# A change to a kernel

A Trainium2 kernel in raw Bass. Each change is traced through the code before it is run; then its result is given, and at the end why.

## The inputs

From the reference program:

~~~python
kernel_name = 'mk_adaln_attn_ffn_d1_seqx_r4_608ff7'
~~~

The reference program's inputs, by name, type and shape:

~~~text
x: float32 [64, 64, 512]
itok_B_0_7: int32 [64]
itok_B_0_6: int32 [64]
L0_cond_weights: float32 [8, 64, 64]
L0_attn_Wq: float32 [512, 2048]
L0_attn_Wk: float32 [512, 2048]
L0_attn_Wv: float32 [512, 2048]
L0_attn_Wb: float32 [512, 16]
L0_attn_bb: float32 [16]
L0_attn_Wg: float32 [512, 2048]
L0_attn_Wo: float32 [2048, 512]
L0_attn_qconv_w: float32 [2048, 4]
L0_attn_qconv_b: float32 [2048]
L0_attn_kconv_w: float32 [2048, 4]
L0_attn_kconv_b: float32 [2048]
L0_attn_qn_w: float32 [128]
L0_attn_qn_b: float32 [128]
L0_attn_kn_w: float32 [128]
L0_attn_kn_b: float32 [128]
L0_cond2_W: float32 [512, 512]
L0_cond2_A: float32 [8, 16, 512]
L0_cond2_Bm: float32 [8, 512, 16]
L0_cond2_scalings: float32 [8]
L0_ffn_weight: float32 [512, 512]
L0_ffn_bias: float32 [512]
~~~

## The kernel

This version passes the check below. Parts that the changes do not touch are left out, as marked.

~~~python
from contextlib import ExitStack
import concourse.bass as bass
from concourse import mybir
F32 = mybir.dt.float32
F32R = mybir.dt.float32r
BF16 = mybir.dt.bfloat16
I32 = mybir.dt.int32
ALU = mybir.AluOpType
ACT = mybir.ActivationFunctionType
AX = mybir.AxisListType
P = 128
LN_EPS = 1e-5
FFN_EPS = 1e-8
QB = 127.0
ROUND = 1.5 * 2.0**23
SPLIT_ORDER = [("o", 0), ("o", 1), ("o", 2), ("o", 3), ("q", 1), ("k", 1), ("g", 1), ("v", 0), ("v", 1),
# ... lines 17 to 23 stand in the diff
    H = Wb.shape[1]
    DK = Wq.shape[1] // H
    KC = D // P
    TOK = B * L
    GROUP = 1024
    HALF = 512
    GROUPS = TOK // GROUP
    TILES = GROUP // P
    HT = HALF // P
    ROWS = GROUP // L
    HROWS = HALF // L
    SET = 4
    SETS = H // SET
    UNITS = SET * 2
# ... lines 38 to 45 left out
               for n, w in (("q", Wq), ("k", Wk), ("g", Wg))}
    wv_parts = Wv.rearrange("(k p) (s c) -> s k p c", p=P, s=SETS)
# ... lines 48 to 53 stand in the diff
            return ctx.enter_context(nc.sbuf_tensor(name, shape, dt))
        def bank(name):
# ... lines 56 to 60 left out
        og_hi, og_lo = sb("og_hi", [P, SET, GROUP], F32R), sb("og_lo", [P, SET, GROUP], F32R)
        acc = sb("acc", [P, TILES, D])
        w_hi = {n: sb(f"w{n}_hi", [P, KC, P], F32R) for n in "qkg"}
        w_lo = {n: sb(f"w{n}_lo", [P, KC, P], F32R) for n in "qkg"}
# ... lines 65 to 72 stand in the diff
        ident_bf = sb("ident_bf", [P, P], BF16)
# ... lines 74 to 80 stand in the diff
        bb_col = sb("bb_col", [H, 1])
        ad_scale = sb("ad_scale", [P, B])
        subj_row = sb("subj_row", [1, B], I32)
        cond_pair = sb("cond_pair", [P, TILES, P])
        beta_tok = sb("beta_tok", [P, TILES, H])
# ... lines 86 to 127 stand in the diff
            return (g * SETS + s) * n + (k + begins_at.get(name, 0))
        def of_group(name, g, n, k):
            return g * n + (k + begins_at.get(name, 0))
# ... lines 131 to 150 left out
            eng.sem_inc(S["passed"], 1)
# ... lines 152 to 156 left out
        def _(sp):
# ... lines 158 to 167 left out
            for i, (cw, cb) in enumerate(((qconv_w, qconv_b), (kconv_w, kconv_b))):
                for s in range(SETS):
                    sp.dma_start(conv_tab[:, s, i, :, 0:4], cw.rearrange("(s j p) t -> s p j t", s=SETS, p=P)[s]
                                 ).then_inc(S["setup_in"], 16)
                    sp.dma_start(conv_tab[:, s, i, :, 4:5], cb.rearrange("(s j p o) -> s p j o", s=SETS, p=P, o=1)[s]
                                 ).then_inc(S["setup_in"], 16)
            for n, w, b in (("q", qn_w, qn_b), ("k", kn_w, kn_b)):
# ... lines 175 to 181 stand in the diff
            sp.dma_start(v[:, 3, 64:65], scalings.rearrange("(n o u) -> n o u", o=1, u=1).broadcast_to([NAD, RANK, 1])
                         ).then_inc(S["setup_in"], 16)
            sp.wait_ge(S["setup_ev"], 4)
            for t in range(KC):
                sp.dma_start(w2t_rows[t * P:(t + 1) * P, :], og_src[:, t, :]).then_inc(S["w2t_out"], 16)
            sp.wait_ge(S["setup_act"], 4)
# ... lines 188 to 198 stand in the diff
                sp.dma_start(raw_slot(name, c), set_src(name, j, 0)).then_inc(S[f"raw_in{c % RAW_SLOTS}"], 16)
            with sp.Fori(0, GROUPS) as g:
                sp.wait_ge(S["pv"], of_set("pv", g, 0, UNITS, 0))
# ... lines 202 to 211 left out
                for u in range(2):
                    sp.wait_ge(S["keep_done"], of_group("keep_done", g, 4, 2 * u + 2))
                    sp.dma_start(keep_rows[:, bass.ds(g * GROUP + u * HALF, HALF)], r["qk"[u]][0:H, :]
                                 ).then_inc(S["keep_out"], 16)
                with sp.Fori(0, SETS) as s:
                    nxt = (s + 1) % SETS
# ... lines 218 to 223 stand in the diff
                    load_keep(0)
                    load_keep(1)
                    for c, (name, j) in enumerate(SPLIT_ORDER):
                        if c in (4, 7, 9, 12, 14, 16):
                            load_keep({4: 2, 7: 3, 9: 4, 12: 5, 14: 6, 16: 7}[c])
                        ahead = name == "v" or j == 0 and name in "qkg"
                        sp.wait_ge(S["w_split"], block_no(g, s, c - RAW_SLOTS + 1))
                        sp.dma_start(raw_slot(name, NFIRST + c), set_src(name, j, nxt if ahead else s)
                                     ).then_inc(S[f"raw_in{(NFIRST + c) % RAW_SLOTS}"], 16)
                for c in range(KC):
# ... lines 234 to 239 stand in the diff
            for i in range(2):
                sp.wait_ge(S[f"out_done{i}"], 16 * GROUPS * TILES // 2)
        @block.gpsimd
        def _(pool):
# ... lines 244 to 270 left out
            with pool.Fori(0, GROUPS) as g:
                with pool.Fori(0, SETS) as s:
# ... lines 273 to 278 left out
                    def split_next(first, last):
                        for c in range(first, last):
# ... lines 281 to 286 left out
                            else:
                                used = 2 * j if j else UNITS
# ... lines 289 to 294 stand in the diff
                            nc.gpsimd.tensor_scalar(r[x_][:], r[x_][:], ln[x_][:, 2:3], ln[x_][:, 1:2],
                                                    ALU.mult, ALU.add).then_inc(S[f"aff_{x_}"], 1)
# ... lines 297 to 315 stand in the diff
                    split("o", c, block_no(g, SETS, c + 1), NFIRST + c, slot_loads(g, SETS, c))
                for i in range(TILES):
                    pool.wait_ge(S["scaled"], of_group("scaled", g, TILES, i + 1))
                    t = gt[i % 2]
                    nc.gpsimd.tensor_tensor(t[:], t[:], bias_b[:], ALU.add).then_inc(S["out_ready"], 1)
                    pool.wait_ge(S["out_ready"], of_group("out_ready", g, TILES, i + 1))
                    nc.gpsimd.tensor_tensor(t[:], t[:], acc[:, i, :], ALU.add).then_inc(S["bias_added"], 1)
        @block.vector
        def _(dve):
            raise_own(dve, "dve")
            count = [0]
            def step(ins):
                count[0] += 1
                ins.then_inc(S["setup_dve"], 1)
                dve.wait_ge(S["setup_dve"], count[0])
# ... lines 331 to 352 left out
            for t in range(KC):
                f = acc[:, KC + t, :]
                step(V.tensor_scalar(f, f, st[:, 6, t:t + 1], ROUND, ALU.mult, ALU.add))
            for t in range(KC):
# ... lines 357 to 371 stand in the diff
            dve.wait_ge(S["setup_pe"], 10)
            for t in range(KC):
                V.tensor_copy(tern[:, :, t * P:(t + 1) * P],
                              h_banks[t][:].bitcast(BF16)[:, 0:D].rearrange("p (k c) -> p k c", k=KC)
# ... lines 376 to 378 left out
            with dve.Fori(0, GROUPS) as g:
# ... lines 380 to 383 left out
                for u in range(2):
                    dve.wait_ge(S["beta_done"], of_group("beta_done", g, 2, u + 1))
                    row = r["qk"[u]][0:H, :]
                    V.tensor_scalar(row, y["qk"[u]][0:H, :], -1.0, 1.0, ALU.mult, ALU.add).then_inc(S["keep_done"], 1)
                    dve.wait_ge(S["keep_done"], of_group("keep_done", g, 4, 2 * u + 1))
                    V.memset(rows8(row)[:, :, 0:1], 0.0).then_inc(S["keep_done"], 1)
                dve.wait_ge(S["beta_t"], of_group("beta_t", g, 1, 1))
                V.tensor_copy(beta_tok[:].rearrange("p i h -> p (i h)"), m0[:, 0:TILES * H]).then_inc(S["beta_tok_done"], 1)
                with dve.Fori(0, SETS) as s:
# ... lines 393 to 407 stand in the diff
                        yy, pp = rows8(y[x_][:]), rows8(pj[x_][:])
                        for k in range(1, 4):
# ... lines 410 to 418 left out
                    def evacuate_v(i):
                        dve.wait_ge(S["v_mm"], of_set("v_mm", g, s, TILES, i + 1))
                        if i == 0:
                            dve.wait_ge(S["pv"], of_set("pv", g, s, UNITS, 0))
                            dve.wait_ge(S["beta_tok_done"], of_group("beta_tok_done", g, 1, 1))
                        bt = beta_tok[:, i, bass.ds(s * SET, SET)].rearrange("p (h o) -> p h o", o=1).broadcast_to([P, SET, P])
                        V.tensor_tensor(v[:, i, :].rearrange("p (h c) -> p h c", h=SET),
                                        gen[i % 2][:].rearrange("p (h c) -> p h c", h=SET), bt, ALU.mult
                                        ).then_inc(S["v_ev"], 1)
                    def weigh(n):
                        dve.wait_ge(S["scores"], of_set("scores", g, s, UNITS, n + 1))
# ... lines 430 to 436 stand in the diff
                        dve.wait_ge(S["gated"], of_set("gated", g, s, UNITS, n + 1))
                        V.tensor_tensor(t[:], m1[:], t[:], ALU.mult).then_inc(S["og_done"], 1)
                        dve.wait_ge(S["og_done"], of_set("og_done", g, s, UNITS, n + 1))
                        V.tensor_copy(hi, t[:]).then_inc(S["oghi_done"], 1)
                        dve.wait_ge(S["oghi_done"], of_set("oghi_done", g, s, UNITS, n + 1))
                        V.tensor_tensor(lo, t[:], hi.bitcast(F32), ALU.subtract).then_inc(S["oglo_done"], 1)
                    def scan(n):
                        dve.wait_ge(S[f"keep_in{n % 2}"], of_set(f"keep_in{n % 2}", g, s, UNITS // 2 * 16, 16 * (n // 2 + 1)))
                        dve.wait_ge(S["pv"], of_set("pv", g, s, UNITS, n))
                        V.tensor_tensor_scan(decay[:], keep[:, n % 2, :], ident4[:].rearrange("p a b -> p (a b)"),
                                             0.0, ALU.mult, ALU.add).then_inc(S["scanned"], 1)
                    def accumulate(i):
                        dve.wait_ge(S["o_mm"], of_set("o_mm", g, s, TILES, i + 1))
                        if i == 0:
                            dve.wait_ge(S["acc_in"], of_group("acc_in", g, 16 * TILES, 16 * TILES))
# ... lines 452 to 459 stand in the diff
                        silu_lo("k", n)
# ... lines 461 to 473 stand in the diff
                    for i in range(HT, TILES):
                        accumulate(i)
# ... lines 476 to 491 left out
                def quantize(u):
# ... lines 493 to 515 left out
                    for i in range(HT):
                        no = HT * u + i
                        a = r["q"] if i % 2 else r["k"]
                        V.tensor_scalar(a[:], h_banks[i][:], st[:, 7, i:i + 1], QB, ALU.mult, ALU.min).then_inc(S["qa"], 1)
                        dve.wait_ge(S["qa"], of_group("qa", g, TILES, no + 1))
                        V.tensor_scalar(a[:], a[:], -QB, ROUND, ALU.max, ALU.add).then_inc(S["qb"], 1)
# ... lines 522 to 537 stand in the diff
                quantize(0)
                scale_out(0)
# ... lines 540 to 543 left out
        def _(act):
            raise_own(act, "act")
            A = nc.scalar
# ... lines 547 to 550 left out
            with act.Fori(0, GROUPS) as g:
# ... lines 552 to 555 left out
                for u in range(2):
                    act.wait_ge(S["z_mm"], of_group("z_mm", g, 2, u + 1))
                    A.activation(y["qk"[u]][0:H, :], h_banks[2 + u][0:H, :], ACT.Sigmoid, bias=bb_col[:]
                                 ).then_inc(S["beta_done"], 1)
                with act.Fori(0, SETS) as s:
# ... lines 561 to 577 stand in the diff
                                     bias=conv[:, i, j, 4:5]).then_inc(S[f"tap0_{x_}"], 1)
                    def silus(x_, n):
                        act.wait_ge(S[f"tap_{x_}"], of_set(f"tap_{x_}", g, s, UNITS * 3, 3 * n + 3))
                        A.activation(s_hi[x_][:], y[x_][:], ACT.Silu).then_inc(S[f"shi_{x_}"], 1)
                        act.wait_ge(S[f"shi_{x_}"], of_set(f"shi_{x_}", g, s, UNITS, n + 1))
# ... lines 583 to 604 stand in the diff
                    for i in range(HT * u, HT * u + HT):
                        act.wait_ge(S["x2_t"], of_group("x2_t", g, TILES, i + 1))
                        A.activation(og_hi[:, :, i * P:(i + 1) * P], gen[i % 2][:].rearrange("p (k c) -> p k c", k=KC),
# ... lines 608 to 619 left out
                def turned(u):
                    for i in range(HT):
                        no = HT * u + i
# ... lines 623 to 630 stand in the diff
                turned(0)
                row_stats(1)
                turned(1)
        @block.tensor
        def _(pe):
            raise_own(pe, "pe")
            T = nc.tensor
            def three(psum, pairs, start=True, stop=True):
                last = None
                for n, (lh, ll, rh, rl) in enumerate(pairs):
                    for m, (a, b) in enumerate(((lh, rh), (lh, rl), (ll, rh))):
                        last = T.matmul(psum, a, b, start=start and n == 0 and m == 0,
                                        stop=stop and n == len(pairs) - 1 and m == 2)
                return last
            pe.wait_ge(S["setup_in"], 16 * SETUP_LOADS)
            pe.wait_ge(S["setup_dve"], 7)
            for k in range(KC):
# ... lines 648 to 651 left out
                for t in range(KC):
                    mm = T.transpose(gen[k % 2][:, t * P:(t + 1) * P], acc[:, t, k * P:(k + 1) * P], ident[:])
                mm.then_inc(S["setup_pe"], 1)
            for k in range(KC):
                mm = T.transpose(m0[:, k * P:(k + 1) * P], v[:, 0, k * P:(k + 1) * P], ident[:])
            mm.then_inc(S["setup_pe"], 1)
            for k in range(KC):
                mm = T.transpose(m1[:, k * P:(k + 1) * P], v[:, 1, k * P:(k + 1) * P], ident[:])
# ... lines 660 to 666 stand in the diff
                mm.then_inc(S["setup_pe"], 1)
            pe.wait_ge(S["setup_ev"], 8)
            pe.wait_ge(S["setup_dve"], SETUP_DVE)
            with pe.Fori(0, GROUPS) as g:
                pe.wait_ge(S["cond_in"], of_group("cond_in", g, 16 * ROWS, 16 * ROWS))
                pe.wait_ge(S["xqt_ev"], of_group("xqt_ev", g, TILES, 0))
                for i in range(TILES):
# ... lines 674 to 676 left out
                    for k in range(KC):
                        mm = T.matmul(gen[i % 2][:, k * P:(k + 1) * P], v[:, i, k * P:(k + 1) * P],
# ... lines 679 to 686 left out
                for u in range(2):
# ... lines 688 to 691 left out
                    for i in range(HT):
                        no = HT * u + i
                        mm = T.transpose(m0[:, no * H:(no + 1) * H], y["qk"[u]][0:H, i * P:(i + 1) * P],
                                         ident[0:H, 0:H])
                mm.then_inc(S["beta_t"], 1)
                with pe.Fori(0, SETS) as s:
                    def variance(n):
# ... lines 699 to 709 stand in the diff
                            c = SPLIT_ORDER.index((x_, j)) + 1 if j else {"q": -2, "k": -1, "g": 0}[x_]
                            pe.wait_ge(S["w_split"], block_no(g, s, c))
                        if x_ == "q":
                            pe.wait_ge(S["gated"], of_set("gated", g, s, UNITS, n))
                        elif x_ == "k":
                            pe.wait_ge(S["tap_k"], of_set("tap_k", g, s, UNITS * 3, 3 * n))
                        else:
                            pe.wait_ge(S["tap_q"], of_set("tap_q", g, s, UNITS * 3, 3 * n + 3))
                        three(pj[x_][:], [(w_hi[x_][:, k, :], w_lo[x_][:, k, :], ht_hi[:, k, cols], ht_lo[:, k, cols])
                                          for k in range(KC)]).then_inc(S[f"proj_{x_}"], 1)
                    def values(i):
                        if i == 0:
                            pe.wait_ge(S["w_split"], block_no(g, s, -3))
                        if i < 2:
                            pe.wait_ge(S["acc_done"], of_set("acc_done", g, s, TILES, 0))
                        else:
                            pe.wait_ge(S["v_ev"], of_set("v_ev", g, s, TILES, i - 1))
                        cols = slice(i * P, (i + 1) * P)
                        three(gen[i % 2][:], [(ht_hi[:, k, cols], ht_lo[:, k, cols], w_hi["v"][:, k, :], w_lo["v"][:, k, :])
# ... lines 729 to 735 stand in the diff
                        T.matmul(cen[x_][:], center[:], s_lo[x_][:], start=False, stop=True).then_inc(S[f"cen_{x_}"], 1)
# ... lines 737 to 748 stand in the diff
                            mm = T.matmul(m1[:, cols], v[:, HT * (n % 2) + i, (n // 2) * P:(n // 2 + 1) * P],
                                          decay[:, cols], start=True, stop=True)
                        mm.then_inc(S["pv"], 1)
                    def project_out(i):
                        if i == 0:
                            pe.wait_ge(S["w_split"], block_no(g, s, 4))
                        if i % HT == 0:
                            pe.wait_ge(S["oglo_done"], of_set("oglo_done", g, s, UNITS, UNITS - 1 + i // HT))
                        if i < 2:
                            pe.wait_ge(S["v_ev"], of_set("v_ev", g, s, TILES, TILES))
                        else:
                            pe.wait_ge(S["acc_done"], of_set("acc_done", g, s, TILES, i - 1))
                        cols = slice(i * P, (i + 1) * P)
# ... lines 762 to 784 stand in the diff
                    for i in range(HT, TILES):
                        project_out(i)
                def turn_x2(u):
                    for i in range(HT * u, HT * u + HT):
# ... lines 789 to 792 left out
                        for k in range(KC):
                            mm = T.transpose(gen[i % 2][:, k * P:(k + 1) * P], acc[:, i, k * P:(k + 1) * P], ident[:])
                        mm.then_inc(S["x2_t"], 1)
# ... lines 796 to 802 stand in the diff
                def dense(u):
                    if u == 0:
                        pe.wait_ge(S["w_split"], block_no(g, SETS, KC))
                        pe.wait_ge(S["gated"], of_set("gated", g, SETS, UNITS, 0))
                    for i in range(HT):
# ... lines 808 to 810 left out
                        cols = slice(u * HALF + i * P, u * HALF + (i + 1) * P)
# ... lines 812 to 814 left out
                    for i in range(HT):
                        cols = slice(i * P, (i + 1) * P)
                        three(h_banks[i][:], [(s_hi["q"][:, cols], s_lo["q"][:, cols], b_hi[:], b_lo[:])],
                              start=False).then_inc(S["h_mm"], 1)
                def ffn(u):
                    def turn(i):
                        no = HT * u + i
                        pe.wait_ge(S["quant"], of_group("quant", g, TILES, no + 1))
                        pe.wait_ge(S["x2_lo"], of_group("x2_lo", g, TILES, TILES))
                        if no >= 2:
# ... lines 825 to 831 stand in the diff
                        pe.wait_ge(S["xqt_ev"], of_group("xqt_ev", g, TILES, no + 1))
# ... lines 833 to 839 stand in the diff
                    for i in range(HT):
# ... lines 841 to 873 left out
~~~

## The check

Each version is built for the chip and then run in the instruction-level simulator with its race detector on. The run must end, and the outputs must be finite and agree with the reference within bounds. A version can fail by a data race, a semaphore race, a deadlock, NaN or inf, wrong values, a read of memory that it has not written, or a refusal by the build. The simulator fills memory that was never written with NaN and refuses most reads of bytes that still belong to an earlier tile. The race detector takes semaphore waits and drains, with what follows from them, as order. Queue order serves between TensorE's matmuls and transposes, except in the row-tile case below; on another engine it does not order a compute instruction's write after an earlier compute instruction's read, whatever the distance. It also counts as data races, when nothing orders them, two engines on one PSUM bank and 32-partition quadrant, reads included; two matmuls from different row tiles of one tiling mode into one bank and quadrant; and two Pool instructions in which different Q7 cores both read or both write the same 16 partitions, the cores being counted from each operand's start partition. A wait on an engine's compute instruction covers its earlier compute instructions. Most reads of SBUF or PSUM bytes last written under another tensor's name are refused, padding included.

## Change 1, to the kernel above

~~~diff
--- before.py
+++ after.py
@@ -17,7 +17,7 @@
                ("q", 2), ("k", 2), ("g", 2), ("v", 2), ("v", 3), ("q", 3), ("k", 3), ("g", 3),
                ("q", 0), ("k", 0), ("g", 0)]
 FIRST_BLOCKS = [("v", 0), ("v", 1), ("v", 2), ("v", 3), ("q", 0), ("k", 0), ("g", 0)]
-RAW_SLOTS = 4
+RAW_SLOTS = 2
 def adaln_attn_ffn(nc, x, subjects, adapters, cond_w, Wq, Wk, Wv, Wb, bb, Wg, Wo, qconv_w, qconv_b,
                    kconv_w, kconv_b, qn_w, qn_b, kn_w, kn_b, W2, A2, B2, scalings, ffn_w, ffn_b, out):
     B, L, D = x.shape
@@ -48,6 +48,7 @@
     wo_rows = Wo.rearrange("(s j p) d -> s j p d", s=SETS, j=SET)
     keep_rows = nc.dram_tensor("keep_rows", [H, TOK], F32).ap()
     w2t_rows = nc.dram_tensor("w2t_rows", [D, D], F32).ap()
+    lora_parts = nc.dram_tensor("lora_parts", [4, P, D], F32).ap()
     gamma_row = nc.dram_tensor("gamma_row", [D], F32).ap()
     with ExitStack() as ctx:
         def sb(name, shape, dt=F32):
@@ -65,8 +66,6 @@
         w_hi["v"], w_lo["v"] = sb("wv_hi", [P, KC, D], F32R), sb("wv_lo", [P, KC, D], F32R)
         w_hi["o"], w_lo["o"] = sb("wo_hi", [P, SET, D], F32R), sb("wo_lo", [P, SET, D], F32R)
         raw = sb("raw", [P, RAW_SLOTS, D])
-        a_hi, a_lo = sb("a_hi", [P, KC, P], F32R), sb("a_lo", [P, KC, P], F32R)
-        b_hi, b_lo = sb("b_hi", [P, D], F32R), sb("b_lo", [P, D], F32R)
         wb_hi, wb_lo = sb("wb_hi", [P, KC, P], F32R), sb("wb_lo", [P, KC, P], F32R)
         tern = sb("tern", [P, KC, D], BF16)
         ident = sb("ident", [P, P])
@@ -74,7 +73,6 @@
         ident4 = sb("ident4", [P, HT, P])
         center = sb("center", [P, P], F32R)
         mean = sb("mean", [P, P], F32R)
-        gamma_b, bias_b = sb("gamma_b", [P, D]), sb("bias_b", [P, D])
         conv_tab = sb("conv_tab", [P, SETS, 2, SET, 5])
         conv = sb("conv", [P, 2, SET, 5])
         ln = {"q": sb("ln_q", [P, 3]), "k": sb("ln_k", [P, 3])}
@@ -86,42 +84,49 @@
         y = {n: sb(f"y_{n}", [P, HALF]) for n in "qk"}
         s_hi = {n: sb(f"s_hi_{n}", [P, HALF], F32R) for n in "qk"}
         s_lo = {n: sb(f"s_lo_{n}", [P, HALF], F32R) for n in "qk"}
+        c_ = {n: sb(f"c_{n}", [P, HALF]) for n in "qk"}
+        sq_hi = {n: sb(f"sq_hi_{n}", [P, HALF], F32R) for n in "qk"}
+        sq_lo = {n: sb(f"sq_lo_{n}", [P, HALF], F32R) for n in "qk"}
         r = {n: sb(f"r_{n}", [P, HALF]) for n in "qk"}
+        t_ = {n: sb(f"t_{n}", [P, HALF]) for n in "qk"}
         keep = sb("keep", [P, 2, HALF])
         decay = sb("decay", [P, HALF])
-        gt = [sb("gt0", [P, HALF]), sb("gt1", [P, HALF])]
-        xq = sb("xq", [P, 2, D], BF16)
-        xqt = sb("xqt", [P, 2, KC, P], BF16)
+        gt = [sb(f"gt{i}", [P, HALF]) for i in range(3)]
+        gamma_b, bias_b = c_["q"], c_["k"]
+        a_hi, a_lo = (t[:].rearrange("p (k c) -> p k c", k=KC) for t in (sq_hi["q"], sq_lo["q"]))
+        b_hi, b_lo = sq_hi["k"], sq_lo["k"]
+        xq = [decay[:, :].bitcast(BF16)[:, i * D:(i + 1) * D] for i in range(2)]
+        xqt = [keep[:, i, :].bitcast(BF16)[:, 0:D] for i in range(2)]
         st = sb("st", [P, 12, HT])
         og_src = v[:, 4:8, :]
         eps_ln = sb("eps_ln", [P, 1])
-        SETUP_LOADS = 2 * KC + 1 + KC + 4 * SETS + 4 + 1 + 1 + 1 + 2
+        SETUP_LOADS = 2 * KC + 1 + KC + 4 * SETS + 4 + 1 + 1 + 2
         SETUP_DVE = 33
         pj = {"q": bank("pj_q"), "k": bank("pj_k")}
         pj["g"] = pj["q"]
         cen = {"q": bank("cen_q"), "k": bank("cen_k")}
+        var = cen
         m0, m1 = bank("m0"), bank("m1")
-        var = {"q": m0, "k": m1}
         gen = [bank("gen0"), bank("gen1")]
         h_banks = [pj["q"], pj["k"], cen["q"], cen["k"]]
-        names = """passed setup_in wb_in gamma_out gamma_in w2t_out setup_pool setup_dve setup_act setup_pe setup_ev
-            x_in cond_in acc_in keep_out raw_in0 raw_in1 raw_in2 raw_in3
+        names = """passed setup_in wb_in gamma_out lora_out lora_in rows_in w2t_out setup_pool setup_dve setup_act setup_pe setup_ev
+            x_in cond_in acc_in keep_out raw_in0 raw_in1
             keep_in0 keep_in1 out_done0 out_done1
             conv_ready w_hi_done w_split aff_q aff_k sqlo_q sqlo_k bias_added out_ready
             ht_mm ht_hi_done ht_lo_done z_mm beta_done keep_done beta_t beta_tok_done
             proj_q proj_k proj_g cen_q cen_k var_q var_k scores pv v_mm o_mm
-            tap0_q tap0_k shi_q shi_k silu_q silu_k sqhi_q sqhi_k sq_q sq_k rs_q rs_k r2_q r2_k gated
+            tap0_q tap0_k shi_q shi_k silu_q silu_k sqhi_q sqhi_k sq_q sq_k cc_q cc_k rs_q rs_k r2_q r2_k gated
             tap_q tap_k slo_q slo_k t2_q t2_k u_q u_k n_q n_k v_ev scanned weighed og_done oghi_done
             oglo_done acc_done
             x2_t x2_hi x2_lo xa_mm xam xam_hi xam_lo w2_mm h_mm ssq absmax small seed quant qa qb xq_t xqt_ev
             ffn_mm scaled""".split()
         S = {n: sem(n) for n in names}
         RAISED = {
-            "pe": ["ht_mm", "pv", "h_mm", "o_mm"],
+            "pe": ["ht_mm", "pv", "h_mm", "o_mm", "ffn_mm"],
             "dve": ["quant", "scaled", "tap_q", "tap_k", "acc_done", "scanned", "oglo_done", "weighed", "og_done",
-                    "u_q", "u_k", "n_q", "n_k"],
+                    "t2_q", "t2_k", "slo_q", "slo_k", "n_q"],
             "act": ["xqt_ev", "gated"],
-            "pool": ["bias_added"],
+            "pool": ["bias_added", "n_k", "sqlo_q", "sqlo_k"],
         }
         begins_at = {name: 1 for group in RAISED.values() for name in group}
         def of_set(name, g, s, n, k):
@@ -175,7 +180,6 @@
                 sp.dma_start(ln[n][:, 0:1], w.rearrange("(p o) -> p o", o=1)).then_inc(S["setup_in"], 16)
                 sp.dma_start(ln[n][:, 1:2], b.rearrange("(p o) -> p o", o=1)).then_inc(S["setup_in"], 16)
             sp.dma_start(bb_col[:], bb.rearrange("(p o) -> p o", o=1)).then_inc(S["setup_in"], 16)
-            sp.dma_start(bias_b[:], ffn_b.rearrange("(o d) -> o d", o=1).broadcast_to([P, D])).then_inc(S["setup_in"], 16)
             sp.dma_start(subj_row[:], subjects.rearrange("(o b) -> o b", o=1)).then_inc(S["setup_in"], 16)
             sp.dma_start(v[:, 3, 0:B].bitcast(I32), adapters.rearrange("(o b) -> o b", o=1).broadcast_to([P, B])
                          ).then_inc(S["setup_in"], 16)
@@ -188,11 +192,13 @@
             sp.wait_ge(S["setup_dve"], 15)
             sp.dma_start(gamma_row.rearrange("(t p) -> p t", p=P), st[:, 1, :]).then_inc(S["gamma_out"], 16)
             sp.wait_ge(S["gamma_out"], 16)
-            sp.dma_start(gamma_b[:], gamma_row.rearrange("(o d) -> o d", o=1).broadcast_to([P, D])).then_inc(S["gamma_in"], 16)
             sp.wait_ge(S["w2t_out"], 16 * KC)
             sp.wait_ge(S["setup_pe"], 10)
             sp.wait_ge(S["setup_dve"], SETUP_DVE)
             sp.wait_ge(S["setup_ev"], 8)
+            for i, t in enumerate((sq_hi["q"], sq_lo["q"], sq_hi["k"], sq_lo["k"])):
+                sp.dma_start(lora_parts[i], t[:].bitcast(F32)).then_inc(S["lora_out"], 16)
+            sp.wait_ge(S["lora_out"], 64)
             for c, (name, j) in enumerate(FIRST_BLOCKS):
                 if c >= RAW_SLOTS:
                     sp.wait_ge(S["w_split"], c - RAW_SLOTS + 1)
@@ -218,6 +224,7 @@
                     def load_keep(n):
                         sp.wait_ge(S["scanned"], of_set("scanned", g, s, UNITS, max(n - 1, 0)))
                         if n == 0:
+                            sp.wait_ge(S["ffn_mm"], of_group("ffn_mm", g, TILES, 0))
                             sp.wait_ge(S["keep_out"], of_group("keep_out", g, 32, 32))
                         row = keep_rows[bass.ds(s * SET + n // 2, 1), bass.ds(g * GROUP + (n % 2) * HALF, HALF)]
                         sp.dma_start(keep[:, n % 2, :], row.broadcast_to([P, HALF])).then_inc(S[f"keep_in{n % 2}"], 16)
@@ -234,6 +241,13 @@
                     sp.wait_ge(S["w_split"], block_no(g, SETS, c - RAW_SLOTS + 1))
                     sp.dma_start(raw_slot("o", NFIRST + c), w2t_rows[c * P:(c + 1) * P, :]
                                  ).then_inc(S[f"raw_in{(NFIRST + c) % RAW_SLOTS}"], 16)
+                for i, t in enumerate((sq_hi["q"], sq_lo["q"], sq_hi["k"], sq_lo["k"])):
+                    n = "qk"[i // 2]
+                    sp.wait_ge(S[f"var_{n}"], of_set(f"var_{n}", g, SETS, UNITS, 0))
+                    sp.dma_start(t[:].bitcast(F32), lora_parts[i]).then_inc(S["lora_in"], 16)
+                for n, (t, row) in {"q": (gamma_b, gamma_row), "k": (bias_b, ffn_b)}.items():
+                    sp.wait_ge(S[f"n_{n}"], of_set(f"n_{n}", g, SETS, UNITS, 0))
+                    sp.dma_start(t[:], row.rearrange("(o d) -> o d", o=1).broadcast_to([P, D])).then_inc(S["rows_in"], 16)
                 for i in range(TILES):
                     sp.wait_ge(S["bias_added"], of_group("bias_added", g, TILES, i + 1))
                     sp.dma_start(out_rows[g, i], gt[i % 2][:]).then_inc(S[f"out_done{i % 2}"], 16)
@@ -289,6 +303,8 @@
                                 pool.wait_ge(S[f"proj_{name}"], of_set(f"proj_{name}", g, s, UNITS, used))
                             split(name, j, block_no(g, s, c + 1), NFIRST + c, slot_loads(g, s, c))
                     def affine(n):
+                        pool.wait_ge(S["u_k"], of_set("u_k", g, s, UNITS, n + 1))
+                        nc.gpsimd.tensor_tensor(r["k"][:], c_["k"][:], r["k"][:], ALU.mult).then_inc(S["n_k"], 1)
                         for x_ in "qk":
                             pool.wait_ge(S[f"n_{x_}"], of_set(f"n_{x_}", g, s, UNITS, n + 1))
                             passed(pool)
@@ -297,19 +313,23 @@
                     def square_lo(x_, n):
                         pool.wait_ge(S[f"sqhi_{x_}"], of_set(f"sqhi_{x_}", g, s, UNITS, n + 1))
                         pool.wait_ge(S[f"sq_{x_}"], of_set(f"sq_{x_}", g, s, UNITS, n + 1))
-                        nc.gpsimd.tensor_tensor(s_lo[x_][:], y[x_][:], s_hi[x_][:].bitcast(F32), ALU.subtract
+                        nc.gpsimd.tensor_tensor(sq_lo[x_][:], y[x_][:], sq_hi[x_][:].bitcast(F32), ALU.subtract
                                                 ).then_inc(S[f"sqlo_{x_}"], 1)
                     early = {0: (0, 2), 1: (2, 6), 2: (7, 9), 3: (9, 11), 4: (12, 14), 5: (14, 16), 7: (17, 19)}
                     late = {1: (6, 7), 3: (11, 12), 5: (16, 17), 7: (19, 20)}
                     for n in range(UNITS):
                         if n:
-                            affine(n - 1)
+                            square_lo("q", n - 1)
+                            square_lo("k", n - 1)
+                        if n > 1:
+                            affine(n - 2)
                         if n in early:
                             split_next(*early[n])
-                        square_lo("q", n)
-                        square_lo("k", n)
                         if n in late:
                             split_next(*late[n])
+                    square_lo("q", UNITS - 1)
+                    square_lo("k", UNITS - 1)
+                    affine(UNITS - 2)
                     affine(UNITS - 1)
                 for c in range(KC):
                     pool.wait_ge(S["o_mm"], of_set("o_mm", g, SETS, TILES, 0))
@@ -357,15 +377,13 @@
                 f = acc[:, KC + t, :]
                 step(V.tensor_scalar(f, f, ROUND, 1.0, ALU.subtract, ALU.min))
             for t in range(KC):
-                step(V.tensor_scalar(xqt[:, t % 2, :, :].rearrange("p k c -> p (k c)") if t < 2 else xq[:, t % 2, :],
-                                     acc[:, KC + t, :], -1.0, None, ALU.max))
+                step(V.tensor_scalar(xqt[t] if t < 2 else xq[t % 2], acc[:, KC + t, :], -1.0, None, ALU.max))
             for t in range(KC):
                 dve.wait_ge(S["setup_pe"], t + 1)
                 V.tensor_copy(og_src[:, t, :], gen[t % 2][:]).then_inc(S["setup_ev"], 1)
             dve.wait_ge(S["setup_pe"], 5)
-            step(V.tensor_copy(a_hi[:].rearrange("p k c -> p (k c)"), m0[:]))
-            step(V.tensor_tensor(a_lo[:].rearrange("p k c -> p (k c)"), m0[:],
-                                 a_hi[:].rearrange("p k c -> p (k c)").bitcast(F32), ALU.subtract))
+            step(V.tensor_copy(sq_hi["q"][:], m0[:]))
+            step(V.tensor_tensor(sq_lo["q"][:], m0[:], sq_hi["q"][:].bitcast(F32), ALU.subtract))
             dve.wait_ge(S["setup_pe"], 6)
             step(V.tensor_copy(b_hi[:], m1[:]))
             step(V.tensor_tensor(b_lo[:], m1[:], b_hi[:].bitcast(F32), ALU.subtract))
@@ -393,15 +411,14 @@
                     def inverse_std(n):
                         for x_ in "qk":
                             dve.wait_ge(S[f"r2_{x_}"], of_set(f"r2_{x_}", g, s, UNITS, n + 1))
-                            V.scalar_tensor_tensor(out=y[x_][:], in0=var[x_][:], scalar=LN_EPS, in1=y[x_][:],
+                            V.scalar_tensor_tensor(out=t_[x_][:], in0=var[x_][:], scalar=LN_EPS, in1=t_[x_][:],
                                                    op0=ALU.add, op1=ALU.mult).then_inc(S[f"t2_{x_}"], 1)
                         for x_ in "qk":
                             dve.wait_ge(S[f"t2_{x_}"], of_set(f"t2_{x_}", g, s, UNITS, n + 1))
-                            V.scalar_tensor_tensor(out=r[x_][:], in0=y[x_][:], scalar=3.0, in1=r[x_][:],
+                            V.scalar_tensor_tensor(out=r[x_][:], in0=t_[x_][:], scalar=3.0, in1=r[x_][:],
                                                    op0=ALU.subtract, op1=ALU.mult).then_inc(S[f"u_{x_}"], 1)
-                        for x_ in "qk":
-                            dve.wait_ge(S[f"u_{x_}"], of_set(f"u_{x_}", g, s, UNITS, n + 1))
-                            V.tensor_tensor(r[x_][:], cen[x_][:], r[x_][:], ALU.mult).then_inc(S[f"n_{x_}"], 1)
+                        dve.wait_ge(S["u_q"], of_set("u_q", g, s, UNITS, n + 1))
+                        V.tensor_tensor(r["q"][:], c_["q"][:], r["q"][:], ALU.mult).then_inc(S["n_q"], 1)
                     def taps(x_, n):
                         j, i = n // 2, "qk".index(x_)
                         dve.wait_ge(S[f"tap0_{x_}"], of_set(f"tap0_{x_}", g, s, UNITS, n + 1))
@@ -430,7 +447,7 @@
                         dve.wait_ge(S["scanned"], of_set("scanned", g, s, UNITS, n + 1))
                         V.tensor_tensor(decay[:], m0[:], decay[:], ALU.mult).then_inc(S["weighed"], 1)
                     def gate_out(n):
-                        t = gt[n % 2]
+                        t = gt[n % 3]
                         hi = og_hi[:, n // 2, (n % 2) * HALF:(n % 2 + 1) * HALF]
                         lo = og_lo[:, n // 2, (n % 2) * HALF:(n % 2 + 1) * HALF]
                         dve.wait_ge(S["pv"], of_set("pv", g, s, UNITS, n + 1))
@@ -452,8 +469,8 @@
                         V.tensor_tensor(acc[:, i, :], acc[:, i, :], gen[i % 2][:], ALU.add).then_inc(S["acc_done"], 1)
                     dve.wait_ge(S["conv_ready"], of_set("conv_ready", g, s, 1, 1))
                     for n in range(UNITS):
-                        if n:
-                            inverse_std(n - 1)
+                        if n > 1:
+                            inverse_std(n - 2)
                         taps("q", n)
                         silu_lo("q", n)
                         taps("k", n)
@@ -461,13 +478,17 @@
                         if n < 2:
                             for i in range(HT):
                                 evacuate_v(HT * n + i)
+                        if n > 1:
+                            weigh(n - 2)
+                            gate_out(n - 2)
                         if n:
-                            weigh(n - 1)
-                            gate_out(n - 1)
-                        scan(n)
-                    accumulate(0)
+                            scan(n - 1)
+                    inverse_std(UNITS - 2)
+                    weigh(UNITS - 2)
+                    gate_out(UNITS - 2)
+                    scan(UNITS - 1)
                     inverse_std(UNITS - 1)
-                    for i in range(1, HT):
+                    for i in range(HT):
                         accumulate(i)
                     weigh(UNITS - 1)
                     gate_out(UNITS - 1)
@@ -522,16 +543,17 @@
                         dve.wait_ge(S["qb"], of_group("qb", g, TILES, no + 1))
                         if no >= 2:
                             dve.wait_ge(S["xq_t"], of_group("xq_t", g, TILES, no - 1))
-                        V.tensor_scalar(xq[:, i % 2, :], a[:], ROUND, None, ALU.subtract).then_inc(S["quant"], 1)
+                        V.tensor_scalar(xq[i % 2], a[:], ROUND, None, ALU.subtract).then_inc(S["quant"], 1)
                 def scale_out(u):
                     for i in range(HT):
                         no = HT * u + i
                         dve.wait_ge(S["ffn_mm"], of_group("ffn_mm", g, TILES, no + 1))
+                        if no == 0:
+                            dve.wait_ge(S["rows_in"], of_group("rows_in", g, 32, 32))
                         if no >= 2:
                             dve.wait_ge(S[f"out_done{no % 2}"], of_group(f"out_done{no % 2}", g, 8 * TILES, 16 * (no // 2)))
                         V.scalar_tensor_tensor(out=gt[no % 2][:], in0=(m0, m1)[no % 2][:], scalar=st[:, 8 + u, i:i + 1],
                                                in1=gamma_b[:], op0=ALU.mult, op1=ALU.mult).then_inc(S["scaled"], 1)
-                dve.wait_ge(S["gamma_in"], 16)
                 x2_low(0)
                 adapt(0)
                 x2_low(1)
@@ -561,17 +583,19 @@
                     def seed(n):
                         for x_ in "qk":
                             act.wait_ge(S[f"var_{x_}"], of_set(f"var_{x_}", g, s, UNITS, n + 1))
+                            if n:
+                                act.wait_ge(S["scores"], of_set("scores", g, s, UNITS, n))
                             if n == 0:
                                 act.wait_ge(S["keep_out"], of_group("keep_out", g, 32, 32))
                             A.activation(r[x_][:], var[x_][:], ACT.Abs_reciprocal_sqrt, bias=eps_ln[:]
                                          ).then_inc(S[f"rs_{x_}"], 1)
                         for x_ in "qk":
                             act.wait_ge(S[f"rs_{x_}"], of_set(f"rs_{x_}", g, s, UNITS, n + 1))
-                            A.activation(y[x_][:], r[x_][:], ACT.Square).then_inc(S[f"r2_{x_}"], 1)
+                            A.activation(t_[x_][:], r[x_][:], ACT.Square).then_inc(S[f"r2_{x_}"], 1)
                     def first_tap(x_, n):
                         i, j = "qk".index(x_), n // 2
                         act.wait_ge(S[f"proj_{x_}"], of_set(f"proj_{x_}", g, s, UNITS, n + 1))
-                        act.wait_ge(S[f"u_{x_}"], of_set(f"u_{x_}", g, s, UNITS, n))
+                        act.wait_ge(S[f"sqlo_{x_}"], of_set(f"sqlo_{x_}", g, s, UNITS, n))
                         if n == 0:
                             act.wait_ge(S["keep_done"], of_group("keep_done", g, 4, 4))
                         A.activation(y[x_][:], pj[x_][:], ACT.Identity, scale=conv[:, i, j, 3:4],
@@ -583,22 +607,28 @@
                         A.activation(y[x_][:], y[x_][:], ACT.Silu).then_inc(S[f"silu_{x_}"], 1)
                     def squares(x_, n):
                         act.wait_ge(S[f"cen_{x_}"], of_set(f"cen_{x_}", g, s, UNITS, n + 1))
-                        A.activation(s_hi[x_][:], cen[x_][:], ACT.Square).then_inc(S[f"sqhi_{x_}"], 1)
+                        if n:
+                            act.wait_ge(S[f"var_{x_}"], of_set(f"var_{x_}", g, s, UNITS, n))
+                        A.activation(sq_hi[x_][:], cen[x_][:], ACT.Square).then_inc(S[f"sqhi_{x_}"], 1)
                         A.activation(y[x_][:], cen[x_][:], ACT.Square).then_inc(S[f"sq_{x_}"], 1)
+                        act.wait_ge(S[f"n_{x_}"], of_set(f"n_{x_}", g, s, UNITS, n))
+                        if n == 0:
+                            act.wait_ge(S["bias_added"], of_group("bias_added", g, TILES, 0))
+                        A.activation(c_[x_][:], cen[x_][:], ACT.Identity).then_inc(S[f"cc_{x_}"], 1)
                     def gate(n):
                         act.wait_ge(S["proj_g"], of_set("proj_g", g, s, UNITS, n + 1))
-                        act.wait_ge(S["oglo_done"], of_set("oglo_done", g, s, UNITS, max(n - 1, 0)))
-                        A.activation(gt[n % 2][:], pj["g"][:], ACT.Silu).then_inc(S["gated"], 1)
+                        act.wait_ge(S["oglo_done"], of_set("oglo_done", g, s, UNITS, max(n - 2, 0)))
+                        A.activation(gt[n % 3][:], pj["g"][:], ACT.Silu).then_inc(S["gated"], 1)
                     act.wait_ge(S["conv_ready"], of_set("conv_ready", g, s, 1, 1))
                     for n in range(UNITS):
-                        if n:
-                            seed(n - 1)
                         first_tap("q", n)
                         silus("q", n)
                         first_tap("k", n)
                         silus("k", n)
+                        gate(n)
+                        if n:
+                            seed(n - 1)
                         squares("q", n)
-                        gate(n)
                         squares("k", n)
                     seed(UNITS - 1)
                 def x2_high(u):
@@ -623,8 +653,7 @@
                         act.wait_ge(S["xq_t"], of_group("xq_t", g, TILES, no + 1))
                         if no >= 2:
                             act.wait_ge(S["ffn_mm"], of_group("ffn_mm", g, TILES, no - 1))
-                        A.activation(xqt[:, i % 2, :, :], gen[i % 2][:].bitcast(BF16)[:, 0:D]
-                                     .rearrange("p (k c) -> p k c", k=KC), ACT.Identity).then_inc(S["xqt_ev"], 1)
+                        A.activation(xqt[i % 2], gen[i % 2][:].bitcast(BF16)[:, 0:D], ACT.Identity).then_inc(S["xqt_ev"], 1)
                 x2_high(0)
                 x2_high(1)
                 row_stats(0)
@@ -660,7 +689,7 @@
             mm.then_inc(S["setup_pe"], 1)
             pe.wait_ge(S["setup_dve"], 29)
             for t in range(KC):
-                src = xqt[:, t % 2, :, :].rearrange("p k c -> p (k c)") if t < 2 else xq[:, t % 2, :]
+                src = xqt[t] if t < 2 else xq[t % 2]
                 for k in range(KC):
                     mm = T.transpose(h_banks[t][:].bitcast(BF16)[:, k * P:(k + 1) * P], src[:, k * P:(k + 1) * P],
                                      ident_bf[:])
@@ -699,11 +728,9 @@
                         for x_ in "qk":
                             pe.wait_ge(S[f"sqhi_{x_}"], of_set(f"sqhi_{x_}", g, s, UNITS, n + 1))
                             pe.wait_ge(S[f"sqlo_{x_}"], of_set(f"sqlo_{x_}", g, s, UNITS, n + 1))
-                            pe.wait_ge(S["weighed" if x_ == "q" else "og_done"], of_set("weighed" if x_ == "q" else "og_done", g, s, UNITS, n))
-                            if n == 0:
-                                pe.wait_ge(S["beta_tok_done"], of_group("beta_tok_done", g, 1, 1))
-                            T.matmul(var[x_][:], mean[:], s_hi[x_][:], start=True, stop=False)
-                            T.matmul(var[x_][:], mean[:], s_lo[x_][:], start=False, stop=True).then_inc(S[f"var_{x_}"], 1)
+                            pe.wait_ge(S[f"cc_{x_}"], of_set(f"cc_{x_}", g, s, UNITS, n + 1))
+                            T.matmul(var[x_][:], mean[:], sq_hi[x_][:], start=True, stop=False)
+                            T.matmul(var[x_][:], mean[:], sq_lo[x_][:], start=False, stop=True).then_inc(S[f"var_{x_}"], 1)
                     def project(x_, n):
                         j, cols = n // 2, slice((n % 2) * HALF, (n % 2 + 1) * HALF)
                         if n == 0 or n % 2 == 0:
@@ -729,7 +756,7 @@
                                               for k in range(KC)]).then_inc(S["v_mm"], 1)
                     def centre(x_, n):
                         pe.wait_ge(S[f"slo_{x_}"], of_set(f"slo_{x_}", g, s, UNITS, n + 1))
-                        pe.wait_ge(S[f"n_{x_}"], of_set(f"n_{x_}", g, s, UNITS, n))
+                        pe.wait_ge(S[f"t2_{x_}"], of_set(f"t2_{x_}", g, s, UNITS, n))
                         if n == 0:
                             pe.wait_ge(S["beta_done"], of_group("beta_done", g, 2, 2))
                         T.matmul(cen[x_][:], center[:], s_hi[x_][:], start=True, stop=False)
@@ -737,12 +764,16 @@
                     def score(n):
                         pe.wait_ge(S["aff_q"], of_set("aff_q", g, s, UNITS, n + 1))
                         pe.wait_ge(S["aff_k"], of_set("aff_k", g, s, UNITS, n + 1))
+                        pe.wait_ge(S["weighed"], of_set("weighed", g, s, UNITS, n))
+                        if n == 0:
+                            pe.wait_ge(S["beta_tok_done"], of_group("beta_tok_done", g, 1, 1))
                         for i in range(HT):
                             cols = slice(i * P, (i + 1) * P)
                             mm = T.matmul(m0[:, cols], r["k"][:, cols], r["q"][:, cols], start=True, stop=True)
                         mm.then_inc(S["scores"], 1)
                     def attend(n):
                         pe.wait_ge(S["weighed"], of_set("weighed", g, s, UNITS, n + 1))
+                        pe.wait_ge(S["og_done"], of_set("og_done", g, s, UNITS, n))
                         pe.wait_ge(S["v_ev"], of_set("v_ev", g, s, TILES, HT * (n % 2 + 1)))
                         for i in range(HT):
                             cols = slice(i * P, (i + 1) * P)
@@ -762,23 +793,24 @@
                         three(gen[i % 2][:], [(og_hi[:, j, cols], og_lo[:, j, cols], w_hi["o"][:, j, :], w_lo["o"][:, j, :])
                                               for j in range(SET)]).then_inc(S["o_mm"], 1)
                     for n in range(UNITS):
+                        project("q", n)
+                        project("k", n)
                         if n:
                             variance(n - 1)
-                        project("q", n)
-                        project("k", n)
                         if n < 2:
                             for i in range(HT):
                                 values(HT * n + i)
+                        project("g", n)
+                        if n > 1:
+                            score(n - 2)
                         centre("q", n)
-                        if n:
-                            score(n - 1)
-                        project("g", n)
                         centre("k", n)
-                        if n:
-                            attend(n - 1)
-                    project_out(0)
+                        if n > 1:
+                            attend(n - 2)
                     variance(UNITS - 1)
-                    for i in range(1, HT):
+                    score(UNITS - 2)
+                    attend(UNITS - 2)
+                    for i in range(HT):
                         project_out(i)
                     score(UNITS - 1)
                     attend(UNITS - 1)
@@ -796,7 +828,9 @@
                 def adapter_down(u):
                     cols = slice(u * HALF, (u + 1) * HALF)
                     pe.wait_ge(S["x2_lo"], of_group("x2_lo", g, TILES, HT * (u + 1)))
-                    if u:
+                    if u == 0:
+                        pe.wait_ge(S["lora_in"], of_group("lora_in", g, 64, 64))
+                    else:
                         pe.wait_ge(S["scaled"], of_group("scaled", g, TILES, HT * u))
                     three(m0[:], [(a_hi[:, k, :], a_lo[:, k, :], og_hi[:, k, cols], og_lo[:, k, cols])
                                   for k in range(KC)]).then_inc(S["xa_mm"], 1)
@@ -825,7 +859,7 @@
                             pe.wait_ge(S["xqt_ev"], of_group("xqt_ev", g, TILES, no - 1))
                         for k in range(KC):
                             mm = T.transpose(gen[i % 2][:].bitcast(BF16)[:, k * P:(k + 1) * P],
-                                             xq[:, i % 2, k * P:(k + 1) * P], ident_bf[:])
+                                             xq[i % 2][:, k * P:(k + 1) * P], ident_bf[:])
                         mm.then_inc(S["xq_t"], 1)
                     def product(i):
                         no = HT * u + i
@@ -833,7 +867,7 @@
                         if no >= 2:
                             pe.wait_ge(S["scaled"], of_group("scaled", g, TILES, no - 1))
                         for k in range(KC):
-                            mm = T.matmul((m0, m1)[no % 2][:], xqt[:, i % 2, k, :], tern[:, k, :],
+                            mm = T.matmul((m0, m1)[no % 2][:], xqt[i % 2][:, k * P:(k + 1) * P], tern[:, k, :],
                                           start=(k == 0), stop=(k == KC - 1))
                         mm.then_inc(S["ffn_mm"], 1)
                     turn(0)
~~~

### Trace

1. The hunks, in the diff's order.
- `RAW_SLOTS` goes from 4 to 2, so `raw` has two slots and two semaphores.
- `lora_parts` is a new DRAM tensor of four [P, D] parts.
- `a_*`, `b_*`, `gamma_b`, `bias_b`, `xq` and `xqt` lose their own buffers and become views of `sq_hi`, `sq_lo`, `c_`, `decay` and `keep`.
- `c_`, `sq_hi`, `sq_lo`, `t_` and a third `gt` are added. `var` moves from `m0`/`m1` to the `cen` banks.
- `RAISED` gains `ffn_mm`, `t2_*`, `slo_*`, `sqlo_*`. `n_k` moves to Pool, and `u_*` leaves.
- SP spills the adapter parts, reloads them per group, and loads gamma and bias late.
- Pool takes over the `n_k` product, and its `affine` lags by two units.
- DVE: `inverse_std`, `weigh` and `gate_out` lag by two units, `scan` by one.
- ACT: `squares` also copies `cen` to `c_`, and `gate` and `seed` move ahead of `squares`.
- PE: `variance` goes after the q and k projections; `score` and `attend` lag by two; `centre` waits on `t2` in place of `n`.

2. Space. With D = 512, each [P, 512] fp32 buffer takes 2048 bytes per partition. Removed: 4096 for raw, 4096 for a, 4096 for b, 4096 for gamma and bias, 4096 for xq and xqt, together 20480. Added: two `c_`, four `sq`, two `t_` and one `gt`, nine times 2048 = 18432. The total shrinks by 2048 bytes.

3. Are the views legal? `decay` has 512 fp32, or 1024 bf16, cut into two runs of 512. `keep[:, i, :]` gives 1024 bf16, of which 512 are used. All slices are step-1 and element-aligned. The setup writes `xqt[0]`, `xqt[1]`, `xq[0]`, `xq[1]` before PE's transposes, which follow `pe.wait_ge(S["setup_dve"], 29)`. The first `keep` load comes after SP's `setup_pe` wait for 10, which covers those transposes.

4. Could the adapter parts be overwritten before they are spilled? ACT's first write of `sq_hi` needs `cen_q`, hence projections from weights split out of `raw`. SP starts those raw loads only after `sp.wait_ge(S["lora_out"], 64)`. That chain closes it.

5. Does the two-slot ring stall the first blocks? SP's load c waits for `w_split` of c - 1 blocks. Pool's first set splits blocks 0 and 1 at n = 0 and 2 to 6 at n = 1. Block 4, ("q", 1), needs `proj_q` for two units; PE does `project("q", 1)` at the head of n = 1. Block 6, ("g", 1), needs `project("g", 1)`, which sits behind `variance(0)`; that needs `square_lo` of unit 0, ahead of the splits on Pool. `load_keep(2)` at c = 4 needs one scan, and DVE issues `scan(0)` at n = 1. The body of `slot_loads` is left out, so its counts are not judged.

6. First trip, n = 0. PE projects, runs `values(0..3)`, projects g, then centres unit 0. `centre("q", 0)` wants `t2_q` at 0*8 + (0 + 1) = 1, which the initial raise supplies. ACT squares unit 0 and copies to `c_`; `n_q` and `n_k` stand at 1, which serves the waits.

7. Is the shared `cen` bank safe for unit 0? PE's variance waits `cc_{x_}`, and ACT's queue is strict FIFO with the copy last of the three reads, so the wait covers them. DVE reads `var` only after `r2`, behind ACT's read for `rs`. The next centre waits for `t2`, the last reader. No conflict here.

8. Second trip, n = 1. PE: project q and k, `variance(0)`, `values(4..7)`, project g, then `centre("q", 1)`, which wants `t2_q` = 2, the increment of unit 0. ACT reaches `seed(0)` before `squares`, so `r2` of unit 0 comes. DVE at n = 1 does taps, silus, `evacuate_v(4..7)` and `scan(0)`, with no wait on new `pv`. It then enters n = 2, where `inverse_std(0)` raises `t2_q` to 2. Centre 1 proceeds.

9. Does ACT's wait on `n_k` in `squares("k", 1)` lock with Pool? Pool runs `square_lo` of unit 1 before `affine(0)`. ACT issues `sqhi_k` and `sq_k` before its wait on `n_k`, so Pool passes both and then raises `n_k` in `affine(0)`. No cycle.

10. Third trip, n = 2, PE. The order is `project("q", 2)`, `project("k", 2)`, `variance(1)`, `project("g", 2)`, `score(0)`, `centre("q", 2)`, `centre("k", 2)`, `attend(0)`. The centre has `pe.wait_ge(S[f"t2_{x_}"], of_set(f"t2_{x_}", g, s, UNITS, n))`, hence 0*8 + (2 + 1) = 3: the raise, unit 0 and unit 1. So `inverse_std(1)` must have begun.

11. Third trip, DVE. `if n > 1: inverse_std(n - 2)` gives `inverse_std(0)`, leaving `t2_q` at 2. Then come taps and silus of unit 2, `weigh(0)` and `gate_out(0)`. `weigh(0)` is served by `score(0)`, which stands before the centre on PE. `gate_out(0)` has `dve.wait_ge(S["pv"], of_set("pv", g, s, UNITS, n + 1))`, which asks for 2: the raise plus `attend(0)`.

12. Can either side get past the other? `attend(0)` is behind `centre("q", 2)` in PE's stream, held by its wait for `t2_q` = 3. `inverse_std(1)` stands at the head of DVE's n = 3, after `gate_out(0)`. The only increments of `t2_q` are in `inverse_std` and the raise, and `pv` comes only from `attend` and the raise. Each engine takes its waits in program order, so the cycle is closed in group 0, set 0, whatever the timing.

13. Could something else fail before that point? `seed(1)` overwrites `r` only after `scores` for unit 0, which also follows the readers of `t_` for that unit. `first_tap` rewrites `y` only after `sqlo` of the previous unit, and `sq_hi` is rewritten after `var`. `gate(2)` uses the fresh `gt[2]`. No earlier race shows in printed lines. The late gamma, bias and adapter reloads of the group's tail are never reached.

14. Weighing. The memory reuse seen up to the third unit is ordered. The certain fault is the cycle at unit 2: PE waits for `t2` of unit 1 before `attend(0)`, while DVE waits for `attend(0)` before computing that `t2`. The forecast is a hang in the first set.

Verdict before the run: it deadlocks (chance of passing: 3 in 100).

### Result

The version deadlocked.

~~~text
DeadlockException: Deadlock detected!
simulate(): machine quiescent with 9 timeline(s) still parked — deadlock:
  Core 0: PE waits for DVE, DVE waits for PE.
  The program has branches, so an instruction said to be still to come may never run.
  Core 0: PE is stuck at I-3258 (Matmult, kernel.py:762): t2_q (Sem172) is 2 and must be >= 3. DVE I-1683 (TensorScalarPtr, kernel.py:414) adds 1 on each pass of its loop, and DVE is stuck in that loop at I-1716; 7 more instructions would add to it.
  Core 0: DVE is stuck at I-1716 (EventSemaphore, just before kernel.py:455): pv (Sem148) is 1 and must be >= 2. PE I-3270 (Matmult, kernel.py:780) would add 1, but comes 9 instructions after I-3258, where PE is stuck; 7 more instructions would add to it.
  Core 0: ACT is stuck at I-2433 (EventSemaphore, just before kernel.py:612): cen_q (Sem143) is 2 and must be >= 3. PE I-3061 (Matmult, kernel.py:763) adds 1 on each pass of its loop, and PE is stuck in that loop at I-3258; 7 more instructions would add to it.
  Core 0: PL is stuck at I-1032 (EventSemaphore, just before kernel.py:280): raw_in0 (Sem117) is 112 and must be >= 128. SP I-577 (DMACopy, kernel.py:238) adds 16 on each pass of its loop, and SP is stuck in that loop at I-4218; 11 more instructions would add to it.
  Core 0: SP is stuck at I-4218 (FusedRegOps, just before kernel.py:230): scanned (Sem179) is 2 and must be >= 3. DVE I-1681 (TensorScalarPtr, kernel.py:463) adds 1 on each pass of its loop, and DV
~~~

## Trying a fix

Step 12 found it: PE I-3258 is `centre("q", 2)` (`t2_q` 2 of 3), DVE I-1716 `gate_out(0)` (`pv` 1 of 2). `attend` must precede `centre`. The lag also locks `load_keep(7)` at c = 16: Pool's n = 5 split awaits `scan(5)`, needing `affine(4)` at n = 6.

~~~diff
--- before.py
+++ after.py
@@ -232,6 +232,6 @@
                     load_keep(1)
                     for c, (name, j) in enumerate(SPLIT_ORDER):
-                        if c in (4, 7, 9, 12, 14, 16):
-                            load_keep({4: 2, 7: 3, 9: 4, 12: 5, 14: 6, 16: 7}[c])
+                        if c in (4, 7, 9, 12, 14, 17):
+                            load_keep({4: 2, 7: 3, 9: 4, 12: 5, 14: 6, 17: 7}[c])
                         ahead = name == "v" or j == 0 and name in "qkg"
                         sp.wait_ge(S["w_split"], block_no(g, s, c - RAW_SLOTS + 1))
@@ -804,8 +804,7 @@
                         if n > 1:
                             score(n - 2)
+                            attend(n - 2)
                         centre("q", n)
                         centre("k", n)
-                        if n > 1:
-                            attend(n - 2)
                     variance(UNITS - 1)
                     score(UNITS - 2)
~~~

With `attend(n - 2)` first, `gate_out(n - 2)` and `scan(n - 1)` finish, and DVE reaches the `inverse_std(n - 1)` that releases `centre(n)`. Block 17 is split at Pool's n = 7, after `affine(4)`, while `scan(7)` runs after DVE's loop, so the later load still arrives. No buffer or count changes. The risk left is the group tail, never yet reached, with its late reloads and left-out waits; the printed orderings there hold. Chance of passing: 77 in 100.

The patched version passed the check.

The run confirms that both moves together remove the cycle; no chip was tried. "`attend` must precede `centre`" is too strong: by the printed lines, issuing `inverse_std(n - 1)` in DVE's trip n, after the taps and any `evacuate_v` and just before `weigh(n - 2)`, should serve too (not run). The swap cures the cycle and adds no order that the waits did not already ask for, since `t2` of n - 1 already lay behind `attend(n - 2)`. The `load_keep(7)` move was not tested alone and comes one weight load later.

## Why change 1 failed

The rule comes from the code and the message: each engine meets its waits in program order, so the increment that a wait needs must not lie behind work queued after the waiter. In the earlier kernel `centre` waited for `n_q`, but `inverse_std(n - 1)` opened DVE's trip n and `attend(0)` stood in PE's n = 1. A chip would hang too (not run), being an unsatisfiable set of semaphore waits.

The trace in hindsight. The forecast was right, and steps 10 to 12 decided it. One detail of step 1 is false: only `gate` moves ahead of `squares`. `seed` opened ACT's trip before the change and now runs later, just before `squares`. The forecast does not rest on it. Step 5 stopped at `load_keep(2)` and left the later loads untraced. At c = 16 `load_keep(7)` wants `scanned` = 7 in the first set, so `scan(5)` in DVE's n = 6: by the printed lines a second cycle, masked by the first and not run by itself. The patched version loads it at c = 17. The bodies of `slot_loads` and `block_no` are left out. The failing run left the late reloads of the group's tail untested; the patched version passed through them.

To carry over. When a software pipeline's lag changes on an engine, or a bank or buffer is given another use, write out for the first, middle and last units which trip raises each wait that the change touches. Check that nothing before that raise in its engine's program order waits, directly or through other engines, for work queued behind the waiter.
